# A change to a kernel

A Trainium2 kernel in raw Bass for eight cores. Each change is traced through the code before it is run; then its result is given, and at the end why.

## The inputs

From the reference program:

~~~python
kernel_name = 'mk_conv_preact_d1_conv_nchw128_cfd58e'
_drawn_inputs = setup_inputs
def setup_inputs(seed: int = 0):
    np.random.seed(seed)
    _w = jnp.asarray
    def _rec_inputs():
        import jax
        import jax.numpy as jnp
        _gk = jax.random.key(seed)
        x = -0.0003929 + 0.9999 * jax.random.normal(jax.random.fold_in(_gk, 1), (2, 128, 256, 256), jnp.float32)
        return x
    x = _rec_inputs()
    def _L0_conv_setup():
        import jax, jax.numpy as jnp
        import numpy as np
        BS = 4
        NH = 8
        DH = 32
        DIN = 128
        DOUT = 128
        H = 256
        W = 256
        B = 2
        key = jax.random.key(seed)
        k1, k2, k3 = jax.random.split(key, 3)
        x = jax.random.normal(k1, (B, DIN, H, W), jnp.float32)
        w_in = jax.random.normal(k2, (3 * NH * DH, DIN), jnp.float32) * 0.05
        b_in = jnp.full((3 * NH * DH,), 0.01, jnp.float32)
        w_out = jax.random.normal(k3, (DOUT, NH * DH), jnp.float32) * 0.05
        b_out = jnp.full((DOUT,), 0.01, jnp.float32)
        d = jnp.abs(jnp.arange(4 * BS, dtype=jnp.float32) - 2 * BS) ** 2.0
        vals = 1.0 / 16.0 * (d[:, None] + d[None, :]).reshape(-1)
        pce = jnp.tile(vals[None, :], (NH, 1)).astype(jnp.float32)
        return {'x': x, 'w_in': w_in, 'b_in': b_in, 'w_out': w_out, 'b_out': b_out, 'pce': pce}
    _L0_conv_all = _L0_conv_setup()
    _L0_conv_in = {k: v for k, v in _L0_conv_all.items() if k in ('w_in', 'b_in', 'w_out', 'b_out', 'pce', )}
    del _L0_conv_all
    return {
        "x": x,
        "L0_conv_w_in": _L0_conv_in["w_in"],
        "L0_conv_b_in": _L0_conv_in["b_in"],
        "L0_conv_w_out": _L0_conv_in["w_out"],
        "L0_conv_b_out": _L0_conv_in["b_out"],
        "L0_conv_pce": _L0_conv_in["pce"],
    }
def setup_inputs(seed=0):
    import zlib
    import numpy as np
    out = dict(_drawn_inputs(seed))
    spreads = {'L0_conv_b_in': (0.009999999776482582, 0.2), 'L0_conv_b_out': (0.009999999776482582, 0.2)}
    factors = {}
    for name, (base, spread) in spreads.items():
        noise = np.random.default_rng([zlib.crc32(name.encode()), seed]).standard_normal(out[name].shape)
        drawn = base * np.exp(spread * noise) if base else spread * noise
        out[name] = jnp.asarray(drawn.astype(out[name].dtype))
    for name, factor in factors.items():
        out[name] = (out[name] * factor).astype(out[name].dtype)
    return out
~~~

## The kernel

This version passes the check below. Parts that the changes do not touch are left out, as marked.

~~~python
from contextlib import ExitStack
import concourse.bass as bass
from concourse import mybir
from concourse.alu_op_type import AluOpType as ALU
BATCH, CH, HEIGHT, WIDTH = 2, 128, 256, 256
HEADS, HEAD_DIM, BLOCK = 8, 32, 4
GROUP_CH = 4
EPS = 1e-5
SCALE = HEAD_DIM ** -0.5
PARTS = 128
HG = 2
HPG = HEADS // HG
HD = HEADS * HEAD_DIM
QB = BLOCK * BLOCK
WIN = 3 * BLOCK
WIN_KEYS = WIN * WIN
GROUP_Q = HPG * QB
STRIP = 2 * BLOCK
KROWS = STRIP + 2 * BLOCK
SPAN = 4 * BLOCK
QUADS = WIDTH // SPAN
PAIRS = QUADS // 2
PAIR_TOKENS = 2 * STRIP * SPAN
PAIR_BLOCKS = 2 * SPAN // BLOCK
KCOLS = WIDTH + 2 * BLOCK
WB = WIN // BLOCK
KB = KROWS // BLOCK
KCB = KCOLS // BLOCK
TILE_CB = PARTS // (KB * QB)
TILES = KCB // TILE_CB
PIECE = 2 * SPAN
PIECES = WIDTH // PIECE
PIECE_TOKENS = PIECE * STRIP
PIECE_CB = PIECE // BLOCK
BAND_B = STRIP // BLOCK
CB_KEYS = BAND_B * QB
PLAIN_ROWS, BLOCKED_ROWS = 0, 1
BLOCKED = 1.0e30
BIG = 3.0e38
CORES = 8
CORES_PER_IMAGE = CORES // BATCH
OWN_ROWS = HEIGHT // CORES_PER_IMAGE
STRIPS = OWN_ROWS // STRIP
BANDS = STRIPS + 1
ALL_PIECES = BANDS * PIECES
ALL_QUADS = STRIPS * QUADS
STAT_ROWS = 4
STAT_BUFS = 8
STAT_LOADS = HEIGHT // STAT_ROWS
STAT_PIECE = 512
STAT_PIECES = STAT_ROWS * WIDTH // STAT_PIECE
STAT_PARTS = (0, 3 * STAT_LOADS // 4, STAT_LOADS)
PAIR_PLACES, QUAD_PLACES, TILES_OF_TWO = 12, 6, 3
WARM_UP, STAY_WARM = 40, 12
AHEAD = 3
EARLY = 2
def build(nc, x_image, x, x_own, w_in_t, b_in_c, w_out_t, b_out_c, pce, ident_d, group_avg_d, head_mask_d, edge_d, out):
    f32 = mybir.dt.float32
    f32r = mybir.dt.float32r
    ACT = mybir.ActivationFunctionType
    ctx = ExitStack()
    with ctx:
        def sb(name, shape, dtype=f32):
            return ctx.enter_context(nc.sbuf_tensor(name, shape, dtype))
        def pb(name):
            return ctx.enter_context(nc.psum_tensor(name, [PARTS, 512], f32))
        def sem(name):
            return ctx.enter_context(nc.semaphore(name))
        w_parts = sb("w_parts", [PARTS, 2, 3 * HD], f32r)
        w_out = sb("w_out", [PARTS, HG, CH])
        b_in = sb("b_in", [PARTS, 3 * HG])
        b_out = sb("b_out", [PARTS, 1])
        ident = sb("ident", [PARTS, PARTS])
        group_avg = sb("group_avg", [PARTS, 2, PARTS])
        head_mask = sb("head_mask", [PARTS, 2])
        edge_block = sb("edge_block", [PARTS, 2])
        zeros = sb("zeros", [PARTS, PARTS], mybir.dt.bfloat16)
        moments = sb("moments", [PARTS, 2, 2])
        var_eps = sb("var_eps", [PARTS, 1])
        minus_half = sb("minus_half", [PARTS, 1])
        norm = sb("norm", [PARTS, 3])
        b_all = sb("b_all", [PARTS, 3 * HG])
        bias_raw = sb("bias_raw", [PARTS, 2, WIN, WIN])
        bias_all = sb("bias_all", [PARTS, 2, 2, 3, WB, WB, QB])
        x_band = sb("x_band", [PARTS, 2, PIECES, PIECE_TOKENS])
        y_strip = sb("y_strip", [PARTS, 2, PAIRS, PAIR_TOKENS])
# ... lines 87 to 94 left out
            "p (b n) -> p b n", b=STAT_BUFS)
        q_diag = sb("q_diag", [PARTS, 2, HG, 2, 4, 2 * QB])
        stats = q_diag[:].rearrange("p j g r i q -> p (j g r i q)")[:, 0:STAT_LOADS * STAT_PIECES * 6].rearrange(
            "p (a s) -> p a s", s=6)
        probs = sb("probs", [PARTS, 2, 2, 2, 2 * WB, KB, QB])
        minus_max = sb("minus_max", [PARTS, 2, 8])
        row_sum = sb("row_sum", [PARTS, 2, 8])
        inv_sum = sb("inv_sum", [PARTS, 2, 8])
        pt_sb = sb("pt_sb", [PARTS, 2 * PAIR_PLACES, 2, HEADS, QB])
        o_left = sb("o_left_sb", [PARTS, HG * PAIR_TOKENS])
        o_sb = sb("o_sb", [PARTS, HG, PAIR_TOKENS])
        kq_bank, vy_bank = pb("kq_bank"), pb("vy_bank")
        o_bank = [pb("o_left"), pb("o_right")]
        s_bank = [pb("s_bank0"), pb("s_bank1")]
        t_bank, th_bank = pb("t_bank"), pb("th_bank")
        loaded_const, bias_in, bias_swapped = sem("loaded_const"), sem("bias_in"), sem("bias_swapped")
        stat_loaded = [sem(f"stat_loaded{n}") for n in range(STAT_BUFS)]
        stat_read = sem("stat_read")
        dve_step, pool_step, tables_ready = sem("dve_step"), sem("pool_step"), sem("tables_ready")
        avg_in, avg_out, var_ready, rstd_ready = sem("avg_in"), sem("avg_out"), sem("var_ready"), sem("rstd_ready")
        mean_ready, mean_seen, bias_ready = sem("mean_ready"), sem("mean_seen"), sem("bias_ready")
        out_bias_made, out_bias_ready = sem("out_bias_made"), sem("out_bias_ready")
        cleared_pool = sem("cleared_pool")
        x_loaded, y_loaded = [[sem(f"{name}{b}") for b in range(2)] for name in ("x_loaded", "y_loaded")]
        y_stored = sem("y_stored")
        xh_rounded, xh_split = sem("xh_rounded"), sem("xh_split")
        k_made, k_shifted, k_ready = sem("k_made"), sem("k_shifted"), sem("k_ready")
        q_made, q_biased, q_ready = sem("q_made"), sem("q_biased"), sem("q_ready")
        v_made, v_ready, v_shifted = sem("v_made"), sem("v_ready"), sem("v_shifted")
        v_placed = [sem("v_placed_even"), sem("v_placed_odd")]
        s_made, biased, exp_done, inverted, normed = (
            sem("s_made"), sem("biased"), sem("exp_done"), sem("inverted"), sem("normed"))
        t_made, pt_act, pt_dve = sem("t_made"), sem("pt_act"), sem("pt_dve")
        o_made, o_ready, o_added, y_made, y_ready = sem("o_made"), sem("o_ready"), sem("o_added"), sem("y_made"), sem("y_ready")
        N_CONST = 8
        N_BIAS = QB
        HALF_TILES = PIECE_CB // TILE_CB // 2
        V_MOVES = PIECE_CB // 2
        HALF = PARTS // TILE_CB
        def pt_place(J, pair):
            return J // 2 % 2 * PAIR_PLACES + J % 2 * QUAD_PLACES + TILES_OF_TWO * pair
        PAIR_TILES = 2 * SPAN // BLOCK // TILE_CB
        V_SHIFTS = TILE_CB
        START = 64
        def at(n):
            return n + START
        def piece_number(b, k):
            return 2 * k + b if b < 2 else b * PIECES + k
        def band_and_piece(n):
            return (n % 2, n // 2) if n < 2 * PIECES else divmod(n, PIECES)
        PIECE_AT = {J: AHEAD + J for J in range(QUADS)}
        PIECE_AT |= {QUADS + 2 + 2 * m: n for m, n in enumerate(range(AHEAD + QUADS, ALL_PIECES))}
        STEPS = ALL_QUADS + 3
        def pieces_made(J):
            return AHEAD + sum(at_J <= J for at_J in PIECE_AT)
        def outputs_made(J):
            return max(0, (J - 3) // 2)
        def piece_seen(G, col):
            return piece_number(G + 1, min(col // PIECE, PIECES - 1))
        def q_bank(n):
            return kq_bank if n >= AHEAD else o_bank[1]
        def slot(r, head):
            return head ^ 2 if r else head
        def window(par, i, r):
            return probs[:, par, i // 2, r, i % 2 * WB:(i % 2 + 1) * WB, r:r + WB, :].rearrange("p c b k -> p c (b k)")
        block = ctx.enter_context(nc.Block())
        @block.sync
        def _(sp):
            for produced in (*x_loaded, *y_loaded, y_stored, *v_placed, v_shifted):
                sp.sem_inc(produced, START)
            def load_band(b):
                if b >= 2:
                    sp.wait_ge(xh_split, at(piece_number(b - 2, PIECES - 1) + 1))
                sp.dma_start(x_band[:, b % 2], x[:, b]).then_inc(x_loaded[b % 2], 16)
            def load_y(G):
                sp.wait_ge(y_stored, at(16 * (G - 1)))
                sp.dma_start(y_strip[:, G % 2], x_own[:, G]).then_inc(y_loaded[G % 2], 16)
            def store_y(G, p0=0, p1=PAIRS):
                sp.wait_ge(y_ready, at(G * PAIRS + p1))
                sp.dma_start(out[:, G, p0:p1], y_strip[:, G % 2, p0:p1]).then_inc(y_stored, 16)
            def place_v(n):
                b, k = band_and_piece(n)
                sp.wait_ge(v_ready, at(n + 1))
                sp.wait_ge(v_placed[n % 2], at(16 * V_MOVES * (n // 2)))
                if b >= 2:
                    sp.wait_ge(v_shifted, at(16 * V_SHIFTS * ((b - 2) * PAIRS + min(k + 2, PAIRS))))
                row0 = 0 if b == 0 else CB_KEYS
                for cb in range(PIECE_CB // 2):
                    tile, to = divmod(1 + k * PIECE_CB + cb, TILE_CB)
                    to = to * KB * QB + row0
                    sp.dma_start(v_all[to:to + CB_KEYS, tile:tile + HALF_TILES + 1:HALF_TILES],
                                 v_stage[cb * CB_KEYS:(cb + 1) * CB_KEYS, n % 2]).then_inc(v_placed[n % 2], 16)
            def shift_v(P):
                first = P % PAIRS * PAIR_TILES
                tiles = slice(first, first + PAIR_TILES if P % PAIRS < PAIRS - 1 else TILES)
                sp.wait_ge(o_made, at(P + 1))
                sp.wait_ge(v_shifted, at(16 * V_SHIFTS * P))
                for cb in range(TILE_CB):
                    to = cb * KB * QB
                    sp.dma_start(v_all[to:to + CB_KEYS, tiles],
                                 v_all[to + CB_KEYS:to + 2 * CB_KEYS, tiles]).then_inc(v_shifted, 16)
            consts = ((w_in, w_in_t), (w_out[:], w_out_t), (b_in[:], b_in_c), (b_out[:], b_out_c),
                      (ident[:], ident_d), (group_avg[:], group_avg_d), (head_mask[:], head_mask_d), (edge_block[:], edge_d))
# ... lines 198 to 229 left out
        def _(pe):
# ... lines 231 to 239 left out
            pe.wait_ge(avg_in, 2)
            nc.tensor.matmul(o_bank[0][:, 0:2], group_avg[:, 1], moments[:, 1], start=False, stop=True).then_inc(avg_out, 1)
            for m in range(STAY_WARM):
                nc.tensor.transpose(t_bank[:, 0:PARTS], ident[:], ident[:])
            pe.wait_ge(mean_ready, 1)
            for c in range(3 * HG):
                mm = nc.tensor.matmul(th_bank[:, c:c + 1], w_in[:, c * PARTS:(c + 1) * PARTS], norm[:, 2:3], start=True, stop=True)
            mm.then_inc(mean_seen, 1)
            PRODUCTS = ((0, 0), (0, 1), (1, 0))
            def project(bank, n, c0):
                for m, (x_part, w_part) in enumerate(PRODUCTS):
                    mm = nc.tensor.matmul(bank, w_parts[:, w_part, c0:c0 + PARTS], xh_parts[:, n % 2, x_part],
                                          start=m == 0, stop=m == len(PRODUCTS) - 1)
                return mm
            def project_k(n):
                pe.wait_ge(xh_split, at(n + 1))
                pe.wait_ge(k_ready, at(n))
                pe.wait_ge(q_biased, at(n))
                for g in range(HG):
                    mm = project(kq_bank[:, g * PIECE_TOKENS:(g + 1) * PIECE_TOKENS], n, (HG + g) * PARTS)
                mm.then_inc(k_made, 1)
            def project_q(n):
                pe.wait_ge(k_ready if n >= AHEAD else q_biased, at(n + 1 if n >= AHEAD else n))
                for g in range(HG):
                    mm = project(q_bank(n)[:, g * PIECE_TOKENS:(g + 1) * PIECE_TOKENS], n, g * PARTS)
                mm.then_inc(q_made, 1)
            def project_v(n, outputs):
                pe.wait_ge(v_ready, at(n))
                pe.wait_ge(y_ready, at(outputs))
                for half in range(2):
                    for m, (x_part, w_part) in enumerate(PRODUCTS):
                        mm = nc.tensor.matmul(
                            vy_bank[:, half * HD:(half + 1) * HD],
                            xh_parts[:, n % 2, x_part, half * PARTS:(half + 1) * PARTS],
                            w_parts[:, w_part, 2 * HD:], start=m == 0, stop=m == len(PRODUCTS) - 1)
                mm.then_inc(v_made, 1)
            def scores(J, side):
                G, t = divmod(J, QUADS)
                if side == 0:
                    pe.wait_ge(q_ready, at(J + 1))
                    pe.wait_ge(k_ready, at(piece_seen(G, t * SPAN) + 1))
                else:
                    pe.wait_ge(k_ready, at(piece_seen(G, (t + 1) * SPAN) + 1))
                pe.wait_ge(biased, at(J * 8 + 4 * side))
                for i in (2 * side, 2 * side + 1):
                    cb = t * (SPAN // BLOCK) + i
                    to_key = WIN_KEYS * (i % 2)
                    for r in range(2):
                        for pair in range(HEADS // 2):
                            g, half = divmod(pair, 2)
                            rows = slice(half * HALF, (half + 1) * HALF)
                            to = 2 * QB * (pair ^ 1 if r else pair)
                            mm = nc.tensor.matmul(
                                s_bank[r][to:to + 2 * QB, to_key:to_key + WIN_KEYS],
                                q_diag[rows, J % 2, g, r, i],
                                k_all[rows, g, cb:cb + WB, r:r + WB, :].rearrange("p c b k -> p c (b k)"),
                                start=True, stop=True)
                mm.then_inc(s_made, 1)
            def transposes(J, pair):
                pe.wait_ge(normed, at(J * 8 + 4 * pair + 4))
                pe.wait_ge(pt_dve, at(J * 2 + pair))
                if pair == 0:
                    pe.wait_ge(out_bias_ready, 1)
                    pe.wait_ge(pt_act, at(J))
                for bank, place, cb in ((t_bank, 0, 0), (th_bank, pair, TILE_CB), (t_bank, 1, 2 * TILE_CB)):
                    keys_first = bank[:].rearrange("p (s r c) -> p s r c", s=2, r=2)
                    for r in range(2):
                        mm = nc.tensor.transpose(
                            keys_first[:, place, r],
                            probs[:, J % 2, pair, r, cb:cb + TILE_CB].rearrange("p c b k -> p (c b k)"), ident[:])
                mm.then_inc(t_made, 1)
            def weigh_v(J, g):
                G, t = divmod(J, QUADS)
                if g == 0:
                    pe.wait_ge(pt_act, at(J + 2))
                    pe.wait_ge(pt_dve, at(J * 2 + 4))
                    last = piece_seen(G, (t + 2) * SPAN)
                    for n in (last - 1, last):
                        pe.wait_ge(v_placed[n % 2], at(16 * V_MOVES * (n // 2 + 1)))
                    pe.wait_ge(o_added, at(J // 2))
                    for half in range(2):
                        rows = slice(half * HALF, (half + 1) * HALF)
                        for h in range(HPG):
                            o = o_bank[half][HEAD_DIM * h:HEAD_DIM * (h + 1), :].rearrange(
                                "p (m i q) -> p m i q", m=2 * HG, i=PAIR_BLOCKS)
                            nc.tensor.matmul(o[:, :, 1 + half:PAIR_BLOCKS:PAIR_BLOCKS // 2], zeros[rows, 0:HEAD_DIM], zeros[rows],
                                             start=True, stop=False)
                place0 = pt_place(J, 0)
                for m, tile in enumerate((2, 0, 4, 1, 3)):
                    for half in range(2):
                        rows = slice(half * HALF, (half + 1) * HALF)
                        i0, i1 = max(0, 2 * tile - 2 + half), min(PAIR_BLOCKS, 2 * tile + 1 + half)
                        place = place0 + TILES_OF_TWO * tile - 2 + half + i0 - (2 * tile - 2 + half)
                        for h in range(HPG):
                            head = g * HPG + h
                            step = HEADS + slot(1, head) - head
                            p = pt_sb[rows, place:place + i1 - i0].rearrange(
                                "p s r h q -> p s (r h) q")[:, :, head:head + step + 1:step]
                            o = o_bank[half][HEAD_DIM * h:HEAD_DIM * (h + 1), g * PAIR_TOKENS:(g + 1) * PAIR_TOKENS].rearrange(
                                "p (r i q) -> p i r q", r=2, i=PAIR_BLOCKS)
                            mm = nc.tensor.matmul(o[:, i0:i1], v_all[rows, 2 * t + tile, head * HEAD_DIM:(head + 1) * HEAD_DIM], p,
                                                  start=False, stop=g == HG - 1 and m == 4)
                if g == HG - 1:
                    mm.then_inc(o_made, 1)
            def project_out(J):
                pe.wait_ge(o_added, at(J // 2 + 1))
                pe.wait_ge(y_ready, at(J // 2))
                pe.wait_ge(v_ready, at(pieces_made(J + 4)))
                for g in range(HG):
                    mm = nc.tensor.matmul(vy_bank[:, 0:PAIR_TOKENS], w_out[:, g], o_sb[:, g], start=g == 0, stop=g == HG - 1)
                mm.then_inc(y_made, 1)
            def project_bias():
                pe.wait_ge(bias_ready, 1)
                for g in range(HG):
                    mm = nc.tensor.matmul(th_bank[:, 0:1], w_out[:, g], b_all[:, 2 * HG + g:2 * HG + g + 1],
                                          start=g == 0, stop=g == HG - 1)
                mm.then_inc(out_bias_made, 1)
            for n in range(AHEAD):
                if n == EARLY:
# ... lines 359 to 361 left out
                if n == 0:
                    project_bias()
                project_v(n, 0)
            for J in range(STEPS):
                for side in range(2):
                    if J + side < ALL_QUADS:
                        scores(J + side, 1 - side)
                    if 0 <= J - 1 < ALL_QUADS:
                        transposes(J - 1, side)
                    if J % 2 == 1 and 0 <= J - 3 < ALL_QUADS:
                        weigh_v(J - 3, side)
                    if side == 0 and J in PIECE_AT:
                        project_k(PIECE_AT[J])
                        project_v(PIECE_AT[J], outputs_made(J))
                    if side == 1 and J in PIECE_AT:
                        project_q(PIECE_AT[J])
                if J % 2 == 0 and J >= 4:
                    project_out(J - 4)
        @block.scalar
        def _(act):
            for q in range(QB):
                ww, hh = q // BLOCK, q % BLOCK
                src = bass.AP(pce.tensor, 16 * (BLOCK - ww) + (BLOCK - hh), [[256, HEADS], [16, WIN], [1, WIN]])
                act.dma_start(bias_raw[q::QB, 0], src).then_inc(bias_in, 16)
            act.wait_ge(bias_in, 16 * N_BIAS)
            for pair in range(HEADS // 2):
                to, src = pair * 2 * QB, (pair ^ 1) * 2 * QB
                act.dma_start(bias_raw[to:to + 2 * QB, 1], bias_raw[src:src + 2 * QB, 0]).then_inc(bias_swapped, 16)
            act.wait_ge(loaded_const, 16 * N_CONST)
            for produced in (k_ready, q_biased, exp_done, pt_act, o_ready):
                act.sem_inc(produced, START)
            def keep_k(n):
                b, k = band_and_piece(n)
                act.wait_ge(k_made, at(n + 1))
                if b >= 2:
                    act.wait_ge(k_shifted, at(n - 2 * PIECES + 1))
                row0 = 0 if b == 0 else BAND_B
                for g in range(HG):
                    ins = nc.scalar.activation(
                        k_all[:, g, 1 + k * PIECE_CB:1 + (k + 1) * PIECE_CB, row0:row0 + BAND_B, :].rearrange("p c b k -> p c (b k)"),
                        kq_bank[:, g * PIECE_TOKENS:(g + 1) * PIECE_TOKENS].rearrange("p (c k) -> p c k", k=CB_KEYS),
                        ACT.Identity, bias=b_all[:, HG + g:HG + g + 1])
                ins.then_inc(k_ready, 1)
            def bias_q(n):
                b, k = band_and_piece(n)
                act.wait_ge(q_made, at(n + 1))
                for g in range(HG):
                    ins = nc.scalar.activation(
                        q_all[:, b % 2, g, :, k * PIECE_CB:(k + 1) * PIECE_CB, :],
                        q_bank(n)[:, g * PIECE_TOKENS:(g + 1) * PIECE_TOKENS].rearrange("p (c b q) -> p b c q", b=BAND_B, q=QB),
                        ACT.Identity, bias=b_all[:, g:g + 1])
                ins.then_inc(q_biased, 1)
            def exps(J, i):
                for r in range(2):
                    n = 2 * i + r
                    act.wait_ge(biased, at(J * 8 + n + 1))
                    w = window(J % 2, i, r)
                    nc.scalar.activation(w, w, ACT.Exp, bias=minus_max[:, J % 2, n:n + 1], scale=-1.0,
                                         accum_out=row_sum[:, J % 2, n:n + 1]).then_inc(exp_done, 1)
            def keep_pt_halves(J):
                act.wait_ge(t_made, at(J * 2 + 2))
                first = pt_place(J, 0) + 1
                ins = nc.scalar.activation(
                    pt_sb[:, first:first + TILES_OF_TWO + 1:TILES_OF_TWO].rearrange("p s r h q -> p s (r h q)"),
                    th_bank[:].rearrange("p (s c) -> p s c", s=2), ACT.Copy)
                ins.then_inc(pt_act, 1)
            def keep_o(P):
                act.wait_ge(o_made, at(P + 1))
                act.wait_ge(o_added, at(P))
                nc.scalar.activation(o_left[:], o_bank[0][:], ACT.Copy).then_inc(o_ready, 1)
            nc.scalar.activation(row_sum[:, 0, 0:1], ident[:, 0:1], ACT.Exp)
            act.wait_ge(bias_ready, 1)
            for n in range(AHEAD):
                keep_k(n)
                bias_q(n)
            for J in range(STEPS):
                if J % 2 == 0 and J >= 4:
                    keep_o(J // 2 - 2)
                for i in range(4):
                    if J < ALL_QUADS:
                        exps(J, i)
                    if i == 3 and 0 <= J - 1 < ALL_QUADS:
                        keep_pt_halves(J - 1)
                    if i == 1 and J in PIECE_AT:
                        keep_k(PIECE_AT[J])
                if J in PIECE_AT:
                    bias_q(PIECE_AT[J])
        @block.gpsimd
        def _(pool):
            nc.gpsimd.memset(zeros[:], 0.0).then_inc(cleared_pool, 1)
            nc.gpsimd.memset(minus_half[:], -0.5).then_inc(cleared_pool, 1)
            nc.gpsimd.memset(v_all[:], 0.0).then_inc(cleared_pool, 1)
            pool.wait_ge(cleared_pool, 3)
            chain = [0]
            def then(ins):
                chain[0] += 1
                ins.then_inc(pool_step, 1)
                pool.wait_ge(pool_step, chain[0])
# ... lines 460 to 485 left out
            def spread_q(J):
                G, t = divmod(J, QUADS)
                pool.wait_ge(q_biased, at(piece_seen(G, t * SPAN) + 1))
                pool.wait_ge(s_made, at(2 * (J - 1)))
                for g in range(HG):
                    for r in range(2):
                        q = q_all[:, (G + r) % 2, g, 1 - r, 4 * t:4 * (t + 1), :]
                        ins = nc.gpsimd.tensor_tensor(
                            q_diag[:, J % 2, g, r].rearrange("p i (h q) -> p h i q", h=2),
                            q.unsqueeze(1).to_broadcast([PARTS, 2, 4, QB]),
                            head_mask[:].unsqueeze(2).unsqueeze(3).to_broadcast([PARTS, 2, 4, QB]), ALU.mult)
                ins.then_inc(q_ready, 1)
            def norms(J, i):
                pool.wait_ge(inverted, at(J * 4 + i + 1))
                for r in range(2):
                    n = 2 * i + r
                    w = window(J % 2, i, r)
                    nc.gpsimd.tensor_scalar(w, w, inv_sum[:, J % 2, n:n + 1], 1.0, ALU.mult, ALU.mult).then_inc(normed, 1)
            def shift_k(n):
                b, k = band_and_piece(n)
                pool.wait_ge(s_made, at(2 * ((b - 2) * QUADS + min(2 * k + 3, QUADS))))
                cols = k_all[:, :, 1 + k * PIECE_CB:1 + (k + 1) * PIECE_CB]
                pool.wait_ge(k_ready, at(piece_number(b - 1, k) + 1))
                for g in range(HG):
                    ins = nc.gpsimd.tensor_copy(cols[:, g, :, 0:BAND_B].rearrange("p c b k -> p c (b k)"),
                                                cols[:, g, :, BAND_B:].rearrange("p c b k -> p c (b k)"))
                ins.then_inc(k_shifted, 1)
# ... lines 513 to 522 left out
                norms(J, 2)
                norms(J, 3)
        @block.vector
        def _(dve):
            chain = [0]
            def then(ins):
                chain[0] += 1
                ins.then_inc(dve_step, 1)
                dve.wait_ge(dve_step, chain[0])
            for produced in (xh_rounded, xh_split, v_ready, biased, inverted, pt_dve, o_added, y_ready):
                dve.sem_inc(produced, START)
            nc.vector.memset(probs[:], 0.0)
            def channel_statistics(part):
                n0, n1 = STAT_PARTS[part:part + 2]
                for n in range(n0, n1):
                    buf_no = n % STAT_BUFS
                    dve.wait_ge(stat_loaded[buf_no], (n // STAT_BUFS + 1) * 16)
                    for k in range(STAT_PIECES):
                        ins = nc.vector.bn_stats(stats[:, n * STAT_PIECES + k, :],
                                                 stat_in[:, buf_no, k * STAT_PIECE:(k + 1) * STAT_PIECE])
                    ins.then_inc(stat_read, 1)
                dve.wait_ge(stat_read, n1)
                m = moments[:, part]
                then(nc.vector.bn_aggr(m, stats[:, n0 * STAT_PIECES:n1 * STAT_PIECES].rearrange("p a s -> p (a s)")))
                then(nc.vector.tensor_tensor(var_eps[:], m[:, 0:1], m[:, 0:1], ALU.mult))
                nc.vector.tensor_tensor(m[:, 1:2], m[:, 1:2], var_eps[:], ALU.add).then_inc(avg_in, 1)
            for part in range(2):
                channel_statistics(part)
            nc.vector.memset(k_all[:, :, 0].rearrange("p g b k -> p g (b k)"), 0.0)
            nc.vector.memset(k_all[:, :, KCB - 1].rearrange("p g b k -> p g (b k)"), 0.0)
            dve.wait_ge(avg_out, 1)
            avg = o_bank[0][:, 0:2]
            then(nc.vector.tensor_copy(norm[:, 0:1], avg[:, 0:1]))
            then(nc.vector.tensor_tensor(var_eps[:], norm[:, 0:1], norm[:, 0:1], ALU.mult))
            then(nc.vector.tensor_tensor(var_eps[:], avg[:, 1:2], var_eps[:], ALU.subtract))
            nc.vector.tensor_scalar(var_eps[:], var_eps[:], EPS, None, ALU.add).then_inc(var_ready, 1)
            dve.wait_ge(rstd_ready, 1)
            nc.vector.tensor_tensor(norm[:, 2:3], norm[:, 0:1], norm[:, 1:2], ALU.mult).then_inc(mean_ready, 1)
            def round_x(n):
                b, k = band_and_piece(n)
                dve.wait_ge(x_loaded[b % 2], at(16 * (b // 2 + 1)))
                dve.wait_ge(v_made, at(n - 1))
                dve.wait_ge(q_made, at(n - 1))
                nc.vector.tensor_scalar(xh_parts[:, n % 2, 0], x_band[:, b % 2, k], norm[:, 1:2], None,
                                        ALU.mult).then_inc(xh_rounded, 1)
            def split_x(n):
                b, k = band_and_piece(n)
                dve.wait_ge(xh_rounded, at(n + 1))
                nc.vector.scalar_tensor_tensor(out=xh_parts[:, n % 2, 1], in0=x_band[:, b % 2, k], scalar=norm[:, 1:2],
                                               in1=xh_parts[:, n % 2, 0], op0=ALU.mult, op1=ALU.subtract).then_inc(xh_split, 1)
            def keep_v(n):
                dve.wait_ge(v_made, at(n + 1))
                dve.wait_ge(v_placed[n % 2], at(16 * V_MOVES * (n // 2)))
                nc.vector.tensor_copy(v_stage[:, n % 2].rearrange("p s c -> p (s c)"), vy_bank[:]).then_inc(v_ready, 1)
            def add_bias(J, i):
                G, t = divmod(J, QUADS)
                if i % 2 == 0:
                    dve.wait_ge(t_made, at(J * 2 + i // 2 - 3))
                dve.wait_ge(s_made, at(J * 2 + i // 2 + 1))
                col = 0 if t == 0 and i == 0 else 2 if t == QUADS - 1 and i == 3 else 1
                for r in range(2):
                    n = 2 * i + r
                    at_edge = (G == 0 and r == 0) or (G == STRIPS - 1 and r == 1)
                    nc.vector.tensor_tensor_reduce(
                        out=window(J % 2, i, r),
                        in0=s_bank[r][:, WIN_KEYS * (i % 2):WIN_KEYS * (i % 2 + 1)].rearrange("p (c k) -> p c k", c=WB),
                        in1=bias_all[:, r, BLOCKED_ROWS if at_edge else PLAIN_ROWS, col].rearrange("p c b k -> p c (b k)"),
                        scale=1.0, scalar=BIG, op0=ALU.add, op1=ALU.min,
                        accum_out=minus_max[:, J % 2, n:n + 1]).then_inc(biased, 1)
            def invert(J, i):
                dve.wait_ge(exp_done, at(J * 8 + 2 * i + 2))
                nc.vector.reciprocal(inv_sum[:, J % 2, 2 * i:2 * i + 2],
                                     row_sum[:, J % 2, 2 * i:2 * i + 2]).then_inc(inverted, 1)
            def keep_pt(J, pair):
                dve.wait_ge(t_made, at(J * 2 + pair + 1))
                first = pt_place(J, pair)
                places = pt_sb[:, first:first + 3:2].rearrange("p s r h q -> p s (r h q)")
                nc.vector.tensor_copy(places, t_bank[:].rearrange("p (s c) -> p s c", s=2)).then_inc(pt_dve, 1)
            def add_o(P):
                dve.wait_ge(o_ready, at(P + 1))
                dve.wait_ge(y_made, at(P))
                nc.vector.tensor_tensor(o_sb[:].rearrange("p g n -> p (g n)"), o_left[:], o_bank[1][:], ALU.add).then_inc(o_added, 1)
            def residual(P):
                G, t = divmod(P, PAIRS)
                if t == 0:
                    dve.wait_ge(y_loaded[G % 2], at(16 * (G // 2 + 1)))
                dve.wait_ge(y_made, at(P + 1))
                y = y_strip[:, G % 2, t]
                nc.vector.scalar_tensor_tensor(out=y, in0=vy_bank[:, 0:PAIR_TOKENS], scalar=b_out[:], in1=y,
                                               op0=ALU.add, op1=ALU.add).then_inc(y_ready, 1)
            dve.wait_ge(tables_ready, 1)
            for n in range(AHEAD + 1):
                round_x(n)
                split_x(n)
                if n == 0:
                    dve.wait_ge(mean_seen, 1)
                    nc.vector.tensor_tensor(b_all[:], b_in[:], th_bank[:, 0:3 * HG], ALU.subtract).then_inc(bias_ready, 1)
                if n == 1:
                    dve.wait_ge(out_bias_made, 1)
                    nc.vector.tensor_tensor(b_out[:], b_out[:], th_bank[:, 0:1], ALU.add).then_inc(out_bias_ready, 1)
                if n > 0:
                    keep_v(n - 1)
                if n == EARLY:
                    add_bias(0, 0)
                    add_bias(0, 1)
            for J in range(STEPS):
                live = J < ALL_QUADS
                if 0 <= J - 1 < ALL_QUADS:
                    invert(J - 1, 2)
                    invert(J - 1, 3)
                if J % 2 == 1 and J >= 5:
                    residual((J - 5) // 2)
                if live:
                    add_bias(J, 2)
                    add_bias(J, 3)
                if J % 2 == 0 and J >= 4:
                    add_o(J // 2 - 2)
                if 0 <= J - 1 < ALL_QUADS:
                    keep_pt(J - 1, 0)
                if live:
                    invert(J, 0)
                    invert(J, 1)
                if J in PIECE_AT:
                    keep_v(PIECE_AT[J])
                if J + 1 < ALL_QUADS:
                    add_bias(J + 1, 0)
                    add_bias(J + 1, 1)
                if 0 <= J - 1 < ALL_QUADS:
                    keep_pt(J - 1, 1)
                if J + 1 in PIECE_AT:
                    round_x(PIECE_AT[J + 1])
                    split_x(PIECE_AT[J + 1])
            residual(ALL_QUADS // 2 - 1)
def kernel(x, L0_conv_w_in, L0_conv_b_in, L0_conv_w_out, L0_conv_b_out, L0_conv_pce):
    import numpy as np
    import concourse.bacc as bacc
    from concourse.bass_utils import run_bass_kernel_spmd
    x, w_in, b_in, w_out, b_out, pce = (
        np.asarray(a) for a in (x, L0_conv_w_in, L0_conv_b_in, L0_conv_w_out, L0_conv_b_out, L0_conv_pce))
# ... lines 662 to 676 left out
    def in_bands(rows):
        blocks = rows.reshape(CH, BANDS, BAND_B, BLOCK, PIECES, PIECE_CB, BLOCK)
        return np.ascontiguousarray(blocks.transpose(0, 1, 4, 5, 2, 6, 3)).reshape(CH, BANDS, PIECES, PIECE_TOKENS)
    def in_pairs(rows):
        blocks = rows.reshape(CH, STRIPS, 2, BLOCK, PAIRS, PAIR_BLOCKS, BLOCK)
        return np.ascontiguousarray(blocks.transpose(0, 1, 4, 2, 5, 6, 3)).reshape(CH, STRIPS, PAIRS, PAIR_TOKENS)
    def in_rows(pairs):
        blocks = pairs.reshape(CH, STRIPS, PAIRS, 2, PAIR_BLOCKS, BLOCK, BLOCK)
        return blocks.transpose(0, 1, 3, 6, 2, 4, 5).reshape(CH, OWN_ROWS, WIDTH)
    arrays = []
    for core in range(CORES):
        b, part = divmod(core, CORES_PER_IMAGE)
        edges = [BLOCKED if part == 0 else 0.0, BLOCKED if part == CORES_PER_IMAGE - 1 else 0.0]
        arrays.append(shared | {
# ... lines 691 to 694 left out
            "edge_d": np.tile(np.array(edges, np.float32), (PARTS, 1)),
        })
    nc = bacc.Bacc("TRN2", target_bir_lowering=False, num_devices=CORES)
    aps = {n: nc.dram_tensor(n, a.shape, mybir.dt.float32, kind="ExternalInput").ap() for n, a in arrays[0].items()}
    out = nc.dram_tensor("out_d", (CH, STRIPS, PAIRS, PAIR_TOKENS), mybir.dt.float32, kind="ExternalOutput").ap()
# ... lines 700 to 705 left out
~~~

## The check

Each version is built for the chip and then run in the instruction-level simulator with its race detector on. The run must end, and the outputs must be finite and agree with the reference within bounds. A version can fail by a data race, a semaphore race, a deadlock, NaN or inf, wrong values, a read of memory that it has not written, or a refusal by the build. The simulator fills memory that was never written with NaN and refuses most reads of bytes that still belong to an earlier tile.

## Change 1, to the kernel above

~~~diff
--- before.py
+++ after.py
@@ -74,7 +74,7 @@
         group_avg = sb("group_avg", [PARTS, 2, PARTS])
         head_mask = sb("head_mask", [PARTS, 2])
         edge_block = sb("edge_block", [PARTS, 2])
-        zeros = sb("zeros", [PARTS, PARTS], mybir.dt.bfloat16)
+        zeros = sb("zeros", [PARTS, PARTS // 2], mybir.dt.bfloat16)
         moments = sb("moments", [PARTS, 2, 2])
         var_eps = sb("var_eps", [PARTS, 1])
         minus_half = sb("minus_half", [PARTS, 1])
@@ -101,10 +101,9 @@
         row_sum = sb("row_sum", [PARTS, 2, 8])
         inv_sum = sb("inv_sum", [PARTS, 2, 8])
         pt_sb = sb("pt_sb", [PARTS, 2 * PAIR_PLACES, 2, HEADS, QB])
-        o_left = sb("o_left_sb", [PARTS, HG * PAIR_TOKENS])
         o_sb = sb("o_sb", [PARTS, HG, PAIR_TOKENS])
         kq_bank, vy_bank = pb("kq_bank"), pb("vy_bank")
-        o_bank = [pb("o_left"), pb("o_right")]
+        o_bank = [pb("o_bank0"), pb("o_bank1")]
         s_bank = [pb("s_bank0"), pb("s_bank1")]
         t_bank, th_bank = pb("t_bank"), pb("th_bank")
         loaded_const, bias_in, bias_swapped = sem("loaded_const"), sem("bias_in"), sem("bias_swapped")
@@ -125,7 +124,7 @@
         s_made, biased, exp_done, inverted, normed = (
             sem("s_made"), sem("biased"), sem("exp_done"), sem("inverted"), sem("normed"))
         t_made, pt_act, pt_dve = sem("t_made"), sem("pt_act"), sem("pt_dve")
-        o_made, o_ready, o_added, y_made, y_ready = sem("o_made"), sem("o_ready"), sem("o_added"), sem("y_made"), sem("y_ready")
+        o_made, o_act, o_dve, y_made, y_ready = sem("o_made"), sem("o_act"), sem("o_dve"), sem("y_made"), sem("y_ready")
         N_CONST = 8
         N_BIAS = QB
         HALF_TILES = PIECE_CB // TILE_CB // 2
@@ -144,7 +143,13 @@
             return (n % 2, n // 2) if n < 2 * PIECES else divmod(n, PIECES)
         PIECE_AT = {J: AHEAD + J for J in range(QUADS)}
         PIECE_AT |= {QUADS + 2 + 2 * m: n for m, n in enumerate(range(AHEAD + QUADS, ALL_PIECES))}
-        STEPS = ALL_QUADS + 3
+        STEPS = ALL_QUADS + 4
+        EVEN = QUADS + 2
+        K_AT = {(J, 0): n for J, n in PIECE_AT.items()}
+        V_AT = {(J, 1): n for J, n in PIECE_AT.items()}
+        Q_AT = {(J, 1) if J < EVEN else (J + 1, 0): n for J, n in PIECE_AT.items()}
+        OUT_AT = {(J, 0 if J < EVEN else 1): J - 5 for J in range(5, STEPS, 2)}
+        WEIGH_AT = {(J0 + 3 + part // 2, part % 2): (J0, part) for J0 in range(0, ALL_QUADS, 2) for part in range(4)}
         def pieces_made(J):
             return AHEAD + sum(at_J <= J for at_J in PIECE_AT)
         def outputs_made(J):
@@ -308,41 +313,45 @@
                             keys_first[:, place, r],
                             probs[:, J % 2, pair, r, cb:cb + TILE_CB].rearrange("p c b k -> p (c b k)"), ident[:])
                 mm.then_inc(t_made, 1)
-            def weigh_v(J, g):
+            def weigh_v(J, part):
                 G, t = divmod(J, QUADS)
-                if g == 0:
+                swapped, tiles = part // 2, ((2, 0, 4), (1, 3))[part % 2]
+                if part == 0:
                     pe.wait_ge(pt_act, at(J + 2))
                     pe.wait_ge(pt_dve, at(J * 2 + 4))
                     last = piece_seen(G, (t + 2) * SPAN)
                     for n in (last - 1, last):
                         pe.wait_ge(v_placed[n % 2], at(16 * V_MOVES * (n // 2 + 1)))
-                    pe.wait_ge(o_added, at(J // 2))
+                    pe.wait_ge(o_act, at(J // 2))
+                    pe.wait_ge(o_dve, at(J // 2))
                     for half in range(2):
                         rows = slice(half * HALF, (half + 1) * HALF)
                         for h in range(HPG):
-                            o = o_bank[half][HEAD_DIM * h:HEAD_DIM * (h + 1), :].rearrange(
-                                "p (m i q) -> p m i q", m=2 * HG, i=PAIR_BLOCKS)
+                            o = o_bank[half][HEAD_DIM * h:HEAD_DIM * (h + 1), 0:PAIR_TOKENS].rearrange(
+                                "p (r i q) -> p r i q", r=2, i=PAIR_BLOCKS)
                             nc.tensor.matmul(o[:, :, 1 + half:PAIR_BLOCKS:PAIR_BLOCKS // 2], zeros[rows, 0:HEAD_DIM], zeros[rows],
                                              start=True, stop=False)
-                place0 = pt_place(J, 0)
-                for m, tile in enumerate((2, 0, 4, 1, 3)):
+                for tile in tiles:
                     for half in range(2):
+                        g = half ^ swapped
                         rows = slice(half * HALF, (half + 1) * HALF)
-                        i0, i1 = max(0, 2 * tile - 2 + half), min(PAIR_BLOCKS, 2 * tile + 1 + half)
-                        place = place0 + TILES_OF_TWO * tile - 2 + half + i0 - (2 * tile - 2 + half)
+                        first = 2 * tile - 2 + half
+                        i0, i1 = max(0, first), min(PAIR_BLOCKS, first + 3)
+                        place = pt_place(J, 0) + TILES_OF_TWO * tile - 2 + half + i0 - first
                         for h in range(HPG):
                             head = g * HPG + h
                             step = HEADS + slot(1, head) - head
                             p = pt_sb[rows, place:place + i1 - i0].rearrange(
                                 "p s r h q -> p s (r h) q")[:, :, head:head + step + 1:step]
-                            o = o_bank[half][HEAD_DIM * h:HEAD_DIM * (h + 1), g * PAIR_TOKENS:(g + 1) * PAIR_TOKENS].rearrange(
+                            o = o_bank[g][HEAD_DIM * h:HEAD_DIM * (h + 1), 0:PAIR_TOKENS].rearrange(
                                 "p (r i q) -> p i r q", r=2, i=PAIR_BLOCKS)
                             mm = nc.tensor.matmul(o[:, i0:i1], v_all[rows, 2 * t + tile, head * HEAD_DIM:(head + 1) * HEAD_DIM], p,
-                                                  start=False, stop=g == HG - 1 and m == 4)
-                if g == HG - 1:
+                                                  start=False, stop=part == 3 and tile == tiles[-1])
+                if part == 3:
                     mm.then_inc(o_made, 1)
             def project_out(J):
-                pe.wait_ge(o_added, at(J // 2 + 1))
+                pe.wait_ge(o_act, at(J // 2 + 1))
+                pe.wait_ge(o_dve, at(J // 2 + 1))
                 pe.wait_ge(y_ready, at(J // 2))
                 pe.wait_ge(v_ready, at(pieces_made(J + 4)))
                 for g in range(HG):
@@ -368,15 +377,16 @@
                         scores(J + side, 1 - side)
                     if 0 <= J - 1 < ALL_QUADS:
                         transposes(J - 1, side)
-                    if J % 2 == 1 and 0 <= J - 3 < ALL_QUADS:
-                        weigh_v(J - 3, side)
-                    if side == 0 and J in PIECE_AT:
-                        project_k(PIECE_AT[J])
-                        project_v(PIECE_AT[J], outputs_made(J))
-                    if side == 1 and J in PIECE_AT:
-                        project_q(PIECE_AT[J])
-                if J % 2 == 0 and J >= 4:
-                    project_out(J - 4)
+                    if (J, side) in OUT_AT:
+                        project_out(OUT_AT[J, side])
+                    if (J, side) in K_AT:
+                        project_k(K_AT[J, side])
+                    if (J, side) in V_AT:
+                        project_v(V_AT[J, side], outputs_made(J))
+                    if (J, side) in Q_AT:
+                        project_q(Q_AT[J, side])
+                    if (J, side) in WEIGH_AT:
+                        weigh_v(*WEIGH_AT[J, side])
         @block.scalar
         def _(act):
             for q in range(QB):
@@ -388,7 +398,7 @@
                 to, src = pair * 2 * QB, (pair ^ 1) * 2 * QB
                 act.dma_start(bias_raw[to:to + 2 * QB, 1], bias_raw[src:src + 2 * QB, 0]).then_inc(bias_swapped, 16)
             act.wait_ge(loaded_const, 16 * N_CONST)
-            for produced in (k_ready, q_biased, exp_done, pt_act, o_ready):
+            for produced in (k_ready, q_biased, exp_done, pt_act, o_act):
                 act.sem_inc(produced, START)
             def keep_k(n):
                 b, k = band_and_piece(n)
@@ -427,25 +437,27 @@
                 ins.then_inc(pt_act, 1)
             def keep_o(P):
                 act.wait_ge(o_made, at(P + 1))
-                act.wait_ge(o_added, at(P))
-                nc.scalar.activation(o_left[:], o_bank[0][:], ACT.Copy).then_inc(o_ready, 1)
+                act.wait_ge(y_made, at(P))
+                nc.scalar.activation(o_sb[:, 0], o_bank[0][:, 0:PAIR_TOKENS], ACT.Copy).then_inc(o_act, 1)
             nc.scalar.activation(row_sum[:, 0, 0:1], ident[:, 0:1], ACT.Exp)
             act.wait_ge(bias_ready, 1)
             for n in range(AHEAD):
                 keep_k(n)
                 bias_q(n)
             for J in range(STEPS):
-                if J % 2 == 0 and J >= 4:
-                    keep_o(J // 2 - 2)
+                if J % 2 == 1 and J >= 5:
+                    keep_o((J - 5) // 2)
                 for i in range(4):
                     if J < ALL_QUADS:
                         exps(J, i)
                     if i == 3 and 0 <= J - 1 < ALL_QUADS:
                         keep_pt_halves(J - 1)
-                    if i == 1 and J in PIECE_AT:
-                        keep_k(PIECE_AT[J])
-                if J in PIECE_AT:
-                    bias_q(PIECE_AT[J])
+                    if i == 1 and (J, 0) in K_AT:
+                        keep_k(K_AT[J, 0])
+                    if i == 1 and (J, 0) in Q_AT:
+                        bias_q(Q_AT[J, 0])
+                if (J, 1) in Q_AT:
+                    bias_q(Q_AT[J, 1])
         @block.gpsimd
         def _(pool):
             nc.gpsimd.memset(zeros[:], 0.0).then_inc(cleared_pool, 1)
@@ -529,7 +541,7 @@
                 chain[0] += 1
                 ins.then_inc(dve_step, 1)
                 dve.wait_ge(dve_step, chain[0])
-            for produced in (xh_rounded, xh_split, v_ready, biased, inverted, pt_dve, o_added, y_ready):
+            for produced in (xh_rounded, xh_split, v_ready, biased, inverted, pt_dve, o_dve, y_ready):
                 dve.sem_inc(produced, START)
             nc.vector.memset(probs[:], 0.0)
             def channel_statistics(part):
@@ -598,10 +610,10 @@
                 first = pt_place(J, pair)
                 places = pt_sb[:, first:first + 3:2].rearrange("p s r h q -> p s (r h q)")
                 nc.vector.tensor_copy(places, t_bank[:].rearrange("p (s c) -> p s c", s=2)).then_inc(pt_dve, 1)
-            def add_o(P):
-                dve.wait_ge(o_ready, at(P + 1))
+            def keep_o(P):
+                dve.wait_ge(o_made, at(P + 1))
                 dve.wait_ge(y_made, at(P))
-                nc.vector.tensor_tensor(o_sb[:].rearrange("p g n -> p (g n)"), o_left[:], o_bank[1][:], ALU.add).then_inc(o_added, 1)
+                nc.vector.tensor_copy(o_sb[:, 1], o_bank[1][:, 0:PAIR_TOKENS]).then_inc(o_dve, 1)
             def residual(P):
                 G, t = divmod(P, PAIRS)
                 if t == 0:
@@ -630,25 +642,27 @@
                 if 0 <= J - 1 < ALL_QUADS:
                     invert(J - 1, 2)
                     invert(J - 1, 3)
-                if J % 2 == 1 and J >= 5:
-                    residual((J - 5) // 2)
+                if J % 2 == 0 and J > EVEN:
+                    residual((J - 6) // 2)
                 if live:
                     add_bias(J, 2)
                     add_bias(J, 3)
-                if J % 2 == 0 and J >= 4:
-                    add_o(J // 2 - 2)
+                if J % 2 == 1 and J >= 5:
+                    keep_o((J - 5) // 2)
                 if 0 <= J - 1 < ALL_QUADS:
                     keep_pt(J - 1, 0)
+                if J % 2 == 1 and 5 <= J < EVEN:
+                    residual((J - 5) // 2)
                 if live:
                     invert(J, 0)
                     invert(J, 1)
-                if J in PIECE_AT:
-                    keep_v(PIECE_AT[J])
                 if J + 1 < ALL_QUADS:
                     add_bias(J + 1, 0)
                     add_bias(J + 1, 1)
                 if 0 <= J - 1 < ALL_QUADS:
                     keep_pt(J - 1, 1)
+                if J in PIECE_AT:
+                    keep_v(PIECE_AT[J])
                 if J + 1 in PIECE_AT:
                     round_x(PIECE_AT[J + 1])
                     split_x(PIECE_AT[J + 1])
~~~

### Trace

**Step 1. Hunks.**
1. `zeros` narrows from 128 to 64 bf16 columns.
2. The SBUF `o_left` goes. The PSUM banks are renamed `o_bank0`, `o_bank1`.
3. `o_ready`, `o_added` become `o_act`, `o_dve`.
4. `STEPS` is 132; `EVEN` is 18; tables `K_AT`, `V_AT`, `Q_AT`, `OUT_AT`, `WEIGH_AT` appear.
5. `weigh_v` takes four parts and writes `o_bank[g]`. `project_out` waits on both new semaphores.
6. The PE loop follows the tables.
7. ScalarE: `o_act` starting value, `keep_o` into `o_sb[:, 0]`, `bias_q` moved.
8. VectorE: `o_dve` starting value, `keep_o` into `o_sb[:, 1]`, `residual` and `keep_v` moved.

**Step 2. Shapes.** `PAIR_TOKENS` = 256, `PAIR_BLOCKS` = 8, `QB` = 16. The zero matmul's output takes 2 rows × 2 blocks × 16 = 64 columns, and `zeros[rows]` supplies 64. `zeros[rows, 0:HEAD_DIM]` still fits. Other uses of `zeros` in PE lines 231 to 239 are not visible. SBUF use only falls.

**Step 3. Are the accumulate bits right in each bank?** `start=True` clears bank `half` on quadrant h, then sets blocks {1,5} for half 0 or {2,6} for half 1. Part 0, half 0: tile 2 covers 2..4, tile 0 covers 0, tile 4 covers 6..7; with 1 and 5 zeroed, all eight blocks are set. Half 1: tile 2 covers 3..5, tile 0 covers 0..1, tile 4 covers 7; with 2 and 6 zeroed, all eight are set. Part 1 therefore adds everywhere. Parts 2 and 3 use `g = half ^ swapped`, so each bank receives the other 64 key rows on set bits. The Trainium skill's PSUM page says a matmul without `first_mm` adds where the bit is set; that gives the full sum over both halves. The last tile of part 3 carries `stop` into both banks.

**Step 4. Does `o_sb` keep its meaning?** Bank g holds heads 4g..4g+3 at partitions 32h, 256 tokens. Previously `o_left + o_bank[1]` gave the same in columns g·256. Now `o_sb[:, g]` is copied from `o_bank[g]`, and `w_out[:, g]` multiplies it. `place` reduces to the former expression, and its moving pattern is unchanged.

**Step 5. Row tiles in one bank.** Within parts 0 and 1, rows 0..63 use bank 0 and rows 64..127 use bank 1; parts 2 and 3 swap. At the part 1 to part 2 boundary, bank 1 changes from rows 64..127 to rows 0..63. Usually (J0+4, 0) first issues scores and transposes. For J0 = 126, part 1 is at (129,1) and part 2 at (130,0) with no scores, transposes or projections between. The PSUM page warns that different row tiles in one bank × quadrant at once collide. This is a real exposure on silicon. Both writers are on the same in-order engine, and the TensorE page says matmuls complete in program order, so the value order holds; overlap stays a residual risk.

**Step 6. Are the output banks and `o_sb` guarded?** Both `keep_o(P)` wait for `o_made` at P+1, incremented at (2P+4,1). ScalarE reads bank 0, VectorE bank 1. The next `weigh_v` part 0, at (2P+5,0), waits for both `o_act` and `o_dve` at P+1. Overwriting `o_sb` waits for `y_made` at P, the completion of the previous `project_out`. `project_out(2P)` waits for both at P+1. START is added by act for `o_act` and by dve for `o_dve`, each once. First trip: `at(0)` = 64 passes after those increments. Last trip: J = 131, P = 63, `OUT_AT[131,1]` = 126. Guarded throughout.

**Step 7. `pt_sb` is now read a step longer.** J0 and J0+4 share places. `keep_pt(J0+4, 0)` and `keep_pt_halves(J0+4)` wait for transposes issued at (J0+5, ·), after part 3 at (J0+4,1). Matmuls finish in order, so the reads are over when `t_made` arrives.

**Step 8. `vy_bank`.** At early J = 5: OUT is at side 0, V at side 1 waits `y_ready` at `outputs_made(5)` = 1. `residual(0)` runs on VectorE in step 5 after `keep_pt(4,0)`, whose transposes precede OUT on PE. Late J = 20: `outputs_made` = 8; `residual(7)` runs at step 20's start, awaiting OUT from (19,1). Residuals: odd 5..17 give 0..6, even 20..130 give 7..62, the tail gives 63; none is missed. OUT waits `v_ready` at `pieces_made(J0+4)`; those V products were issued by (J0+4,1), and `keep_v` runs by the end of that VectorE step.

**Step 9. Can the moved `keep_v` or `keep_o` block a cycle?** VectorE step 5 reaches `keep_o(0)` after `add_bias(5,3)`, needing `scores(5,1)`, first at PE (5,0). PE then waits for `o_dve` in OUT. Nothing before `keep_o` needs a later PE item. `keep_v` now follows `keep_pt(J-1,1)`; PE (J,1) issues scores, transposes, then V. Next `round_x(n)` needs V and Q of n-2, issued in an earlier step. No cycle there.

**Step 10. Late Q.** For n = 19: K at (18,0), V at (18,1), Q at (19,0); `bias_q` at ScalarE step 19, i = 1. K and Q share `kq_bank`: Q waits `k_ready` n+1, and K(20) at (20,0) waits `q_biased` at 20, given in step 19. Consumer: piece 19 serves strip 1, t = 6, quad 22, whose `spread_q` already waits for scores of quad 20. Middle and last pieces keep the same distance; piece 71 has Q at (123,0). xh slots stay protected by `q_made` and `v_made`. `q_all`'s older band was last read about eleven quads before. Early Q remains at side 1.

**Step 11. `o_bank[1]` at start.** Pieces 0..2 use it for Q. PE's `project_k(3)` waits `q_biased` at 3 before the first `weigh_v` at step 3, so those ScalarE reads have ended.

**Step 12. Sync and v.** `shift_v(P)` waits `o_made`, now one step later, after every v read of that pair. Weigh for J0 needs pieces whose V is at J0-2 or J0 at the earliest strips, before (J0+3,0). `place_v` for piece 16 needs `shift_v(1)`, at step 6, while V of 16 is at 13. The order in sync lines 198 to 229 and the pool loop is not visible.

**Step 13. Weighing.** No printed line fails. The riskiest new access is PE's overwrite of both output banks at (2P+5,0), closed by `pe.wait_ge(o_act, at(J // 2))` and `pe.wait_ge(o_dve, at(J // 2))`. The remaining doubts are the tail row-tile change in bank 1, and the unseen sync order. The version is expected to pass.

Verdict before the run: it passes the check (chance of passing: 83 in 100).

### Result

The version failed with a data race.

~~~text
PsumBankConflict: PSUM bank conflict (core 0): PE WRITE(o_bank1) and the earlier PE WRITE(o_bank1) both use PSUM bank 3, partitions 0-31, and nothing orders them: the earlier instruction is PE instruction #413 and engine PE is only synchronized with PE instructions through #400. PSUM collision: two Tensor Engine matmuls from different row tiles (stationary operands at SBUF partitions 64 and 0, tiling mode 64x32) write the same PSUM bank quadrant (partitions 0-31 and 0-31) without ordering. The PE array runs different row tiles of one tiling mode concurrently; on trn2 this is NRT error 1004 (PSUM_COLLISION) at 4 or more fp32 columns per matmul and silently wrong sums at 1-2 columns.
Prior Instruction I-1469 :  PE Matmult out=[dt.float32@o_bank1_set+80:[[512, 32], [16, 3], [128, 2], [1, 16]]] in=[dt.float32@pt_sb_set+395328:[[6144, 64], [256, 3], [160, 2], [1, 16]], dt.float32@v_all_set+541568:[[8448, 64], [1, 32]]] start_tensor_calc=False stop_tensor_calc=False tile_size=(64, 32) tile_position=(64, 0) 
Current Instruction I-1510 :  PE Matmult out=[dt.float32@o_bank1_set+32:[[512, 32], [16, 3], [128, 2], [1, 16]]] in=[dt.float32@pt_sb_set+1088:[[6144, 64], [256, 3], [160, 2], [1, 16]], dt.float32@v_all_set+640:[[8448, 64], [1, 32]]] start_tensor_calc=False stop_tensor_calc=False tile_size=(64, 32) tile_position=(0, 0) 
~~~

## Trying a fix

Step 5 saw this exposure in bank 1. #413 is part 1 (tile 3, head 4, rows 64..127); I-1510 is part 2 (tile 2, head 4, rows 0..63). Waits between reach only #400, and queue order does not suffice, so part 2 must await part 1's completion.

~~~diff
--- before.py
+++ after.py
@@ -126,4 +126,5 @@
         t_made, pt_act, pt_dve = sem("t_made"), sem("pt_act"), sem("pt_dve")
         o_made, o_act, o_dve, y_made, y_ready = sem("o_made"), sem("o_act"), sem("o_dve"), sem("y_made"), sem("y_ready")
+        o_halfway = sem("o_halfway")
         N_CONST = 8
         N_BIAS = QB
@@ -332,4 +333,6 @@
                             nc.tensor.matmul(o[:, :, 1 + half:PAIR_BLOCKS:PAIR_BLOCKS // 2], zeros[rows, 0:HEAD_DIM], zeros[rows],
                                              start=True, stop=False)
+                if part == 2:
+                    pe.wait_ge(o_halfway, J // 2 + 1)
                 for tile in tiles:
                     for half in range(2):
@@ -348,4 +351,6 @@
                             mm = nc.tensor.matmul(o[:, i0:i1], v_all[rows, 2 * t + tile, head * HEAD_DIM:(head + 1) * HEAD_DIM], p,
                                                   start=False, stop=part == 3 and tile == tiles[-1])
+                if part == 1:
+                    mm.then_inc(o_halfway, 1)
                 if part == 3:
                     mm.then_inc(o_made, 1)
~~~

Matmuls complete in order, so the increment on part 1's last matmul covers both row tiles, and part 2 waits for it in both banks. The increment precedes the wait on PE, so it cannot deadlock; counts run from 1 to 64, one per pair. The next pair's part 0 already waits for both `keep_o` copies. The cost is one semaphore. A later fault in the moved schedule or in unseen lines remains the main risk. Chance of passing: 88 in 100.

The patched version passed the check.

The run confirms that the wait on `o_halfway` orders part 1 before part 2 in both banks and that the check finds no second fault in the moved schedule; the patched version was not run on a chip. This cures the fault. It gives up only the overlap of the two parts' matmuls. The printed code shows no other place to mend: the next pair's part 0 already waits for `o_act` and `o_dve`.

## Why change 1 failed

The deciding rule stands in the message and in the Trainium skill's PSUM page: software must synchronize different row tiles of one tiling mode that write one PSUM bank and quadrant. The kernel before the change used `o_bank[half]`, which kept each row tile in its own bank.

A chip is exposed too (not run). At J0 = 126, where part 2 follows part 1 with no scores, transposes or projections between, the matmuls at the boundary have 96 columns each, and the PSUM page measured error 1004 from 4 upward.

The trace in hindsight. Step 5 found the very pair and dismissed it. It named bank 1 alone, though bank 0 changes from rows 0..63 to rows 64..127 at the same boundary. It assumed that in-order completion made the overlap no more than "a residual risk", and stressed J0 = 126 because "Usually (J0+4, 0) first issues scores and transposes". Instructions in between are not a wait on part 1, and the conflict was reported at J = 0.

The printed code showed this. `weigh_v` itself did not signal part 1's completion, since `if part == 3:` guards its only increment, and part 2 had no wait of its own. Completion order keeps the sums in sequence but does not keep two concurrent writers apart.

Step 13 then wrote "No printed line fails", against step 5's own "real exposure on silicon". Step 6's "Guarded throughout" is true of the copies and of the next pair's first write, but not of the output banks between parts 1 and 2.

The numbers recounted in steps 8 and 10 hold. Step 12's order holds, but its "J0-2 or J0" is not exact: at J0 = 2 the wait is for pieces 4 and 5, whose V products are at steps 1 and 2.

To carry over. When a change makes matmuls from different row tiles of one tiling mode accumulate into one PSUM bank and quadrant, look for a semaphore wait on the first tile's completion, direct or through another engine that waited for it, or an explicit drain, before the second tile writes. Matmul issue or completion order, and unrelated matmuls in between, do not replace that wait or drain.
